# A change to a kernel

A Trainium2 kernel in raw Bass. Each change is traced through the code before it is run; then its result is given, and at the end why.

## The inputs

The reference program's inputs, by name, type and shape:

~~~text
L0_attn_x: float32 [8, 512, 256]
L0_attn_sf_w: float32 [256, 256]
L0_attn_sf_b: float32 [256]
L0_attn_mask: float32 [256, 256]
L0_attn_wq: float32 [256, 256]
L0_attn_bq: float32 [256]
L0_attn_wk: float32 [256, 256]
L0_attn_bk: float32 [256]
L0_attn_wv: float32 [256, 256]
L0_attn_bv: float32 [256]
L0_attn_wo: float32 [256, 256]
L0_attn_bo: float32 [256]
L0_attn_ff1_w: float32 [1024, 256]
L0_attn_ff1_b: float32 [1024]
L0_attn_ff2_w: float32 [256, 1024]
L0_attn_ff2_b: float32 [256]
L0_attn_g1: float32 [256]
L0_attn_b1: float32 [256]
L0_attn_g2: float32 [256]
L0_attn_b2: float32 [256]
L0_attn_g3: float32 [256]
L0_attn_b3: float32 [256]
L0_ffn_centroids: float32 [8, 256]
L0_ffn_ln_g: float32 [8, 256]
L0_ffn_ln_b: float32 [8, 256]
L0_ffn_w1: float32 [8, 1024, 256]
L0_ffn_b1: float32 [8, 1024]
L0_ffn_w2: float32 [8, 256, 1024]
L0_ffn_b2: float32 [8, 256]
~~~

## The kernel

This version passes the check below. Parts that the changes do not touch are left out, as marked.

~~~python
from contextlib import ExitStack
import concourse.bass as bass
from concourse import mybir
ALU = mybir.AluOpType
ACT = mybir.ActivationFunctionType
AX = mybir.AxisListType
F32 = mybir.dt.float32
BF16 = mybir.dt.bfloat16
I32 = mybir.dt.int32
U32 = mybir.dt.uint32
P = 128
NB, S, H = 8, 512, 256
NT = S // P
KD = H // P
NH, D = 16, 16
FF = 4 * H
FM = FF // P
NG = 4
GPAIRS = NH // 8
STEPS = 5 * GPAIRS
NE = 8
N_TOK = NB * S
# ... lines 23 to 30 stand in the diff
NCON = C_DESC + 2 * NT * NE + NT
NSLC = NE * 32 + NE * NE + N_SLOT * NE + N_SLOT
E_G, E_B, E_B1, E_B2 = 0, 2, 4, 12
EW = 12 + H
PIECES = (((0, 0, 0),), ((0, 3, 0), (0, 1, 128)), ((0, 2, 0), (1, 2, 256)), ((1, 0, 0),), ((1, 3, 0), (1, 1, 128)))
# ... lines 36 to 41 stand in the diff
        self.n = 0
    def up(self):
        self.n += 1
        return self.n
def build(nc, x, sfw, sfm, wq, wk, wv, wo, ff1, ff2, cent, rows, cols, consts, slotc, w1, w2, epack, out):
# ... lines 47 to 75 stand in the diff
    desc8 = con[:, C_DESC:C_DESC + NT * NE].rearrange("p (t e) -> p t e", t=NT)
    ebase = con[:, C_DESC + NT * NE:C_DESC + NT * NE + NE]
    tok0 = con[:, NCON - NT:NCON]
    sfT = sb("sfT", [P, KD, H])
    wqk = sb("wqk", [P, 2, KD, H])
    wqT, wkT = wqk[:, 0, :, :], wqk[:, 1, :, :]
    slc = wqk[0:1, :, :, :].rearrange("p a k h -> p (a k h)")[:, 0:NSLC]
    tmp = sfT[0:1, :, :].rearrange("p k h -> p (k h)")[:, 0:N_SLOT * NE]
    wvT = sb("wvT", [P, KD, H])
    woT = sb("woT", [P, KD, H])
    ff1T = sb("ff1T", [P, KD, FF])
    ff2T = sb("ff2T", [P, FM, H])
    centT = sb("centT", [P, KD, NE])
    col = sb("col", [P, NCOL])
    bkm = sb("bkm", [P, KD, 2])
    triu_b = sb("triu_b", [P, P], BF16)
# ... lines 92 to 103 stand in the diff
    qT = parts["qT"].rearrange("p (k s) -> p k s", k=KD)
    kT = parts["kT"].rearrange("p (k g s) -> p k g s", k=KD, g=2)
    vA = parts["vA"].rearrange("p (t h c) -> p t h c", t=NT, h=NH)
    att = parts["att"].rearrange("p (b f s) -> p b f s", b=2, f=4)
    nT = parts["nT"].rearrange("p (g q c) -> p g q c", g=2, c=32)
    nD = parts["nD"].rearrange("p (q c) -> p q c", c=32)
    ctxT = parts["ctxT"].rearrange("p (k s) -> p k s", k=KD)
    avg = att[:, 0, 0, 0:P]
    b1b = att[:, 0, 1, 0:KD * P].rearrange("p (k q) -> p k q", k=KD)
    warm = att[:, 1, 0, :]
    x2 = sb("x2", [P, NT, H])
    den = sb("den", [P, 2, S // 32])
    rden = sb("rden", [P, 2, S // 32])
    xh = sb("xh", [P, NT, H])
    xT = sb("xT", [P, KD, S])
    xT3 = sb("xT3", [P, KD, S])
    hT = sb("hT", [P, FM, S])
    sfM = hT[:, 0, :].rearrange("p (k h) -> p k h", k=KD)
    sfG = hT[:, 1, :].rearrange("p (k h) -> p k h", k=KD)
    zrow = hT[:, 2, 0:XW]
    r2 = sb("r2", [P, NT, H])
    x4 = sb("x4", [P, NT, XW])
    x4T = xT
    xT0 = xT
# ... lines 128 to 130 left out
    base = sb("base", [P, NE])
# ... lines 132 to 135 left out
    toki = sb("toki", [P, NT], I32)
    cnt, til, end = sb("cnt", [1, NE]), sb("til", [1, NE]), sb("end", [1, NE])
    stats = {w: sb(f"st_{w}", [P, NT, 6]) for w in NORMS}
    mv = {w: sb(f"mv_{w}", [P, NT, 2]) for w in NORMS}
    rstd = {w: sb(f"rs_{w}", [P, NT]) for w in NORMS}
    nmean = sb("nmean", [P, NT])
    neg1 = sb("neg1", [P, NT])
# ... lines 143 to 151 stand in the diff
    s_rs = {w: sem(f"s_rs_{w}") for w in NORMS}
    s_nm0, s_nm = sem("s_nm0"), sem("s_nm")
    s_xh = {w: sem(f"s_xh_{w}") for w in NORMS}
    s_T = {w: sem(f"s_T_{w}") for w in NORMS}
    s_Te = {w: sem(f"s_Te_{w}") for w in NORMS}
# ... lines 157 to 160 left out
    s_s, s_sd, s_sa, s_av = sem("s_s"), sem("s_sd"), sem("s_sa"), sem("s_av")
    s_nT = sem("s_nT")
# ... lines 163 to 166 left out
    h_var, h_eps, h_rs, h_xh, h_T, h_Te = (sem(f"h_{n}") for n in ("var", "eps", "rs", "xh", "T", "Te"))
    s_dve = sem("s_dve")
    def row(k):
        return rowb[:, k, :].unsqueeze(1).broadcast_to([P, NT, H])
# ... lines 171 to 174 left out
    def pe_keep_warm(eng, bank, count):
        for _ in range(count):
            eng.matmul(ps[:, bank, :], ident, con[:, 0:512], start=True, stop=True)
    def pe_transposes(eng, src, banks, done):
        for kd in range(KD):
# ... lines 180 to 182 left out
    def pe_start(eng):
        eng.wait_ge(s_warm, 1)
        for _ in range(6):
            eng.matmul(ps[:, 7, :], warm[:, 0:P], warm, start=True, stop=True)
        eng.wait_ge(s_load_c, 16)
        for kd in range(KD):
            pe_x_T(eng, 0, kd, 4 + kd)
        eng.wait_ge(s_sfg, 2)
        for kd in range(KD):
            eng.matmul(ps[:, 1, 0:H], b1b[:, kd, :], sfT[:, kd, :], start=kd == 0, stop=kd == KD - 1)
        for kd in range(KD):
            last = eng.matmul(ps[:, 0, 0:H], avg, sfG[:, kd, :], start=kd == 0, stop=kd == KD - 1)
        last.then_inc(s_sfc, 1)
        for _ in range(2):
            eng.matmul(ps[:, 7, :], warm[:, 0:P], warm, start=True, stop=True)
    def pe_x_T(eng, b, kd, bank):
        eng.wait_ge(s_x, 16 * (b + 1))
        if b:
            eng.wait_ge(s_nT, NG * b - 1)
# ... lines 202 to 206 left out
    def pe_sf(eng, b):
        if b == 0:
            eng.wait_ge(s_const, 1)
# ... lines 210 to 223 left out
        for kd, ready in ((0, s_Te["ln2"]), (1, s_Td["ln2"])):
# ... lines 225 to 293 left out
        for kd in range(KD):
# ... lines 295 to 328 left out
        for kd in range(KD):
# ... lines 330 to 337 left out
        last = pe_affinity_tiles(eng, (2 * h, 2 * h + 1))
# ... lines 339 to 380 left out
    def pe_program(eng):
        pe_start(eng)
        pe_sf(eng, 0)
        pe_keep_warm(eng, 7, 5)
        pe_ln2_T(eng, 0)
        for b in range(NB):
            if b == 1:
                eng.wait_ge(s_load_f, 3 * 16)
            pe_batch(eng, b)
        f = NB - 1
        pe_keep_warm(eng, 0, 4)
        pe_ln3_T(eng, f)
        for k in range(2 * FM):
            if k == 2:
                pe_ln4_T(eng, f - 1)
            if k == 4:
                pe_affinity(eng, f - 1)
            if k == 7:
                pe_rank(eng, f - 1)
            if k == 2 * FM - 2:
                pe_half_T(eng, 0)
            pe_unit(eng, f, k)
        pe_affinity_half(eng, f, 0)
        pe_keep_warm(eng, 0, 3)
        pe_half_T(eng, 1)
        pe_affinity_half(eng, f, 1)
        pe_rank(eng, f)
# ... lines 408 to 431 left out
        for kd in range(KD):
# ... lines 433 to 446 left out
        for kd in range(KD):
# ... lines 448 to 496 left out
        eng.scalar_tensor_tensor(out=o, in0=i, scalar=0.0, in1=m, op0=ALU.max, op1=ALU.mult).then_inc(s_sd, 1)
# ... lines 498 to 558 left out
    def dve_rank(eng, g):
        eng.wait_ge(s_rk, g + 1)
        r = ps[:, 5, 64:64 + (NT + 1) * NE].rearrange("p (t e) -> p t e", e=NE)
        eng.tensor_tensor(posf[:, :, :], r[:, 0:NT, :], base[:, :].unsqueeze(1).broadcast_to([P, NT, NE]),
                          ALU.add).then_inc(s_dve, 1)
        eng.wait_ge(s_dve, dve.up())
        eng.tensor_tensor(base[:, :], r[:, NT, :], base[:, :], ALU.add)
        eng.tensor_tensor(posf[:, :, :], posf[:, :, :], oh[:, 1:NT + 1, :], ALU.mult).then_inc(s_dve, 1)
        eng.wait_ge(s_dve, dve.up())
        eng.tensor_reduce(pos1[:, :], posf[:, :, :], AX.X, ALU.add).then_inc(s_dve, 1)
        eng.wait_ge(s_dve, dve.up())
        for t in range(NT):
            eng.wait_ge(s_scat[t], 16 * (g + 1))
        eng.tensor_copy(posi[:, :], pos1[:, :])
        eng.tensor_copy(toki[:, :], tokf[:, :]).then_inc(s_dve, 1)
        eng.wait_ge(s_dve, dve.up())
        eng.tensor_scalar(tokf[:, :], tokf[:, :], float(S), None, ALU.add).then_inc(s_pos, 1)
        eng.wait_ge(s_pos, g + 2)
    def dve_norm_half(eng, b, h, last):
        last.then_inc(s_dve, 1)
        eng.wait_ge(s_dve, dve.up())
# ... lines 580 to 582 left out
        if h == 0:
            eng.wait_ge(s_xstore, 16 * b)
# ... lines 585 to 626 left out
        dve_ln3(eng, b)
    def dve_slot_table(eng):
        eng.wait_ge(s_slc, 16)
        o = 0
        k128 = slc[:, o:o + NE * 32].rearrange("p (e k) -> p e k", e=NE)
# ... lines 632 to 644 stand in the diff
        t8 = tmp[:, 0:NE * NE].rearrange("p (e f) -> p e f", e=NE)
        eng.tensor_tensor(t8, til[:, :].unsqueeze(1).broadcast_to([1, NE, NE]), le, ALU.mult).then_inc(s_dve, 1)
# ... lines 647 to 654 stand in the diff
        eng.wait_ge(s_dve, dve.up())
        eng.tensor_tensor(ind, ind, eb, ALU.mult).then_inc(s_dve, 1)
        eng.wait_ge(s_dve, dve.up())
        eng.tensor_reduce(tabf[:, 1, :], ind, AX.X, ALU.max).then_inc(s_dve, 1)
# ... lines 659 to 665 stand in the diff
        eng.wait_ge(s_dve, dve.up())
        eng.tensor_scalar(tabf[:, 1, :], tabf[:, 1, :], float(NE * N_TOK), None, ALU.min).then_inc(s_dve, 1)
# ... lines 668 to 674 stand in the diff
        eng.wait_ge(s_tab, 1)
    def dve_program(eng):
        dve_start(eng)
        dve_ln1_stats(eng, 0)
        dve_first_constants(eng)
        dve_mean_var(eng, "ln2", dve_add_sf(eng, 0))
        dve_ln2(eng, 0)
        dve_ln2_T(eng, 0)
        for b in range(NB):
            dve_batch(eng, b)
        f = NB - 1
        dve_ln3_T(eng, f)
        dve_ln4_T(eng, f - 1)
        dve_affinity(eng, f - 1)
        dve_rank(eng, f - 1)
        dve_norm_half(eng, f, 0, dve_add_ffn(eng, f, 0))
        dve_norm_half(eng, f, 1, dve_add_ffn(eng, f, 1))
        dve_affinity(eng, f)
        dve_rank(eng, f)
        dve_slot_table(eng)
    def act_x_T(eng, b, kd, bank):
# ... lines 696 to 700 left out
        eng.activation(xT0[:, kd, :], ps[:, bank, :], ACT.Copy).then_inc(s_xTe, 1)
    def act_ln2_T(eng, b):
        eng.wait_ge(s_T["ln2"], 2 * b + 1)
        eng.wait_ge(s_sf, 2 * b + 2)
        eng.activation(xT[:, 0, :], ps[:, 0, :], ACT.Identity, bias=col[:, C_B2:C_B2 + 1],
                       scale=col[:, C_G2:C_G2 + 1]).then_inc(s_Te["ln2"], 1)
    def act_queries(eng, b):
        if b:
            eng.wait_ge(s_s, STEPS * b)
        else:
            eng.wait_ge(s_const, 3)
        for m in range(KD):
            eng.wait_ge(s_q, 2 * b + m + 1)
            eng.activation(qT[:, m, :], ps[:, 2 + m, :], ACT.Identity,
                           bias=col[:, C_BQ + m:C_BQ + m + 1]).then_inc(s_qe, 1)
    def act_keys(eng, b):
        for m in range(KD):
            eng.wait_ge(s_k, 2 * b + m + 1)
            for par, mask in ((0, C_ME), (1, C_MO)):
                last = eng.activation(kT[:, m, par, :], ps[:, 4 + m, :], ACT.Identity, bias=bkm[:, m, par:par + 1],
                                      scale=col[:, mask:mask + 1])
            last.then_inc(s_ke, 1)
    def act_ln3_T(eng, b):
        eng.wait_ge(s_T["ln3"], 2 * b + 1)
        if b:
            eng.wait_ge(s_f1, FM * b)
        eng.activation(xT3[:, 0, :], ps[:, 6, :], ACT.Identity, bias=col[:, C_B3:C_B3 + 1],
                       scale=col[:, C_G3:C_G3 + 1]).then_inc(s_Te["ln3"], 1)
    def act_ffn1(eng, b, m):
        eng.wait_ge(s_f1, FM * b + m + 1)
        if m == 0:
            eng.wait_ge(s_f2, 2 * b) if b else eng.wait_ge(s_pad, 16)
        eng.activation(hT[:, m, :], ps[:, 6 + m % 2, :], ACT.Relu,
                       bias=col[:, C_F1B + m:C_F1B + m + 1]).then_inc(s_f1e, 1)
    def act_scores(eng, b, n):
        pieces, buf = PIECES[n % 5], n % 2
        eng.wait_ge(s_sd, STEPS * b + n + 1)
        if STEPS * b + n >= 2:
            eng.wait_ge(s_av, STEPS * b + n - 1)
# ... lines 740 to 744 left out
        eng.activation(o, i, ACT.Relu).then_inc(s_sa, 1)
    def act_ln4(eng, g):
# ... lines 747 to 750 left out
        for t in range(NT):
            last = eng.activation(x4[:, t, 0:H], r2[:, t, :], ACT.Identity, bias=nmean[:, t:t + 1],
                                  scale=rstd["ln4"][:, t:t + 1])
# ... lines 754 to 783 left out
    def act_program(eng):
        eng.wait_ge(s_fill, 1)
        eng.activation(spare[:, 3:4], spare[:, 2:3], ACT.Identity)
        act_x_T(eng, 0, 0, 4)
        act_x_T(eng, 0, 1, 5)
        act_ln2_T(eng, 0)
        for b in range(NB):
            act_batch(eng, b)
        f = NB - 1
        act_ln4(eng, f - 1)
        act_ln3_T(eng, f)
        for m in range(FM):
            act_ffn1(eng, f, m)
            if m == 1:
                act_ln4_T(eng, f - 1)
        act_half_T(eng, 0)
        act_half_T(eng, 1)
    def pool_rstd(eng, b, w):
        eng.wait_ge(s_var[w], b + 1)
        eng.tensor_tensor(rstd[w][:, :], mv[w][:, :, 1], eps4[:, 0:NT], ALU.add).then_inc(s_eps[w], 1)
        eng.wait_ge(s_eps[w], b + 1)
        eng.tensor_tensor(rstd[w][:, :], rstd[w][:, :], nhalf[:, 0:NT], ALU.pow).then_inc(s_rs[w], 1)
# ... lines 806 to 810 left out
    def pool_pre_a(eng, b):
# ... lines 812 to 816 left out
        eng.tensor_tensor(x1[:, :, :], xin[:, :, :], row(0), ALU.add).then_inc(s_pa, 1)
    def pool_pre_b(eng, b):
        if b:
            eng.wait_ge(s_r2, b)
        eng.tensor_tensor(xkf[:, :, :], xin[:, :, :], row(2), ALU.add).then_inc(s_pb, 1)
    def pool_pre2(eng, b):
# ... lines 823 to 826 left out
        eng.tensor_tensor(x2[:, :, :], x1[:, :, :], row(1), ALU.add).then_inc(s_xb2, 1)
    def pool_scatter_ids(eng, g):
        for t in range(NT):
            eng.wait_ge(s_scat[t], 16 * (g + 1))
        eng.wait_ge(s_pos, g + 2)
        eng.tensor_tensor(spare[:, 3:4], spare[:, 2:3], spare[:, 2:3], ALU.add)
        for t in range(NT):
            eng.indirect_dma_start(out=table, out_offset=bass.IndirectOffsetOnAxis(ap=posi[:, t:t + 1], axis=0),
                                   in_=toki[:, t:t + 1], in_offset=None).then_inc(s_scat[t], 16)
    def pool_residual2(eng, b):
# ... lines 837 to 839 left out
        eng.tensor_tensor(r2[:, :, :], xkf[:, :, :], x2[:, :, :], ALU.add).then_inc(s_r2, 1)
    def pool_half_rstd(eng, h):
        v = rstd["ln4"][:, 2 * h:2 * h + 2]
        eng.wait_ge(h_var, h + 1)
        eng.tensor_tensor(v, mv["ln4"][:, 2 * h:2 * h + 2, 1], eps4[:, 0:2], ALU.add).then_inc(h_eps, 1)
        eng.wait_ge(h_eps, h + 1)
        eng.tensor_tensor(v, v, nhalf[:, 0:2], ALU.pow).then_inc(h_rs, 1)
# ... lines 847 to 862 left out
    def pool_program(eng):
        eng.memset(spare[:, 2:4], 0.0)
        eng.memset(nhalf[:, :], -0.5)
        eng.memset(eps4[:, :], EPS)
        eng.memset(neg1[:, :], -1.0)
        eng.memset(ones_b[:, :], 1.0)
        eng.memset(oh[:, :, :], 0.0)
        eng.memset(x4[:, :, H:XW], 0.0)
        eng.memset(padid[:, :], N_TOK)
        eng.memset(zrow, 0.0).then_inc(s_fill, 1)
        eng.wait_ge(s_fill, 1)
        pool_rstd(eng, 0, "ln1")
        pool_pre_a(eng, 0)
        pool_pre_b(eng, 0)
        pool_rstd(eng, 0, "ln2")
        eng.memset(vA[:, :, :, D + 1:32], 0.0)
        eng.memset(vA[:, :, :, D:D + 1], 1.0).then_inc(s_fill, 1)
        w = (NE + 1) * N_TOK // P // NT
        for t in range(NT):
            eng.dma_start(table.rearrange("(p c) o -> p (c o)", p=P)[:, t * w:(t + 1) * w],
                          padid[:, t * w:(t + 1) * w]).then_inc(s_scat[t], 16)
        for b in range(NB):
            pool_batch(eng, b)
        f = NB - 1
        pool_residual2(eng, f)
        pool_scatter_ids(eng, f - 1)
# ... lines 889 to 896 stand in the diff
            eng.wait_ge(s_pb, b)
            eng.wait_ge(s_var["ln1"], b)
            eng.wait_ge(s_xT, 2 * b)
        eng.dma_start(xin[:, :, :], x[b * S:(b + 1) * S, :].rearrange("(t p) h -> p t h", p=P)).then_inc(s_x, 16)
    def sp_store_x(eng, g):
        eng.wait_ge(s_oh, g + 1)
        eng.dma_start(xs_dram[g * S:(g + 1) * S, :].rearrange("(t p) c -> p t c", p=P),
                      x4[:, :, :]).then_inc(s_xstore, 16)
    def sp_program(eng):
        sp_load_x(eng, 0)
        eng.dma_start(con[:, :], consts).then_inc(s_load_c, 16)
        for d, src in ((sfT[:, :, :], sfw), (sfM[:, :, :], sfm), (col[:, :], cols)):
            eng.dma_start(d, src).then_inc(s_load_s, 16)
        eng.dma_start(rowb[:, :, :], rows).then_inc(s_load, 16)
        for d, src in ((wqT[:, :, :], wq), (wkT[:, :, :], wk), (wvT[:, :, :], wv), (woT[:, :, :], wo)):
            eng.dma_start(d, src).then_inc(s_load_a, 16)
        for d, src in ((ff1T[:, :, :], ff1), (ff2T[:, :, :], ff2), (centT[:, :, :], cent)):
            eng.dma_start(d, src).then_inc(s_load_f, 16)
        eng.wait_ge(s_fill, 1)
        eng.dma_start(xs_dram[N_TOK:N_TOK + P, :], zrow).then_inc(s_pad, 16)
# ... lines 917 to 1107 stand in the diff
        if j:
            eng.wait_ge(p_xTe, j)
        for kd in range(KD):
# ... lines 1111 to 1246 stand in the diff
    from concourse.bass_utils import run_bass_kernel_spmd
    a = {k: np.asarray(v) for k, v in inputs.items()}
    def by_rows(w):
        return np.ascontiguousarray(w.T.reshape(-1, P, w.shape[0]).transpose(1, 0, 2))
# ... lines 1251 to 1254 left out
    half = (np.arange(P) // D % 2)[:, None]
    scale = f32(D ** -0.5)
    cols = np.concatenate([column(a[c + n]) for n in ("g1", "b1", "g2", "b2", "g3", "b3", "bq", "bk", "ff1_b")]
                          + [(half == 0) * scale, (half == 1) * scale], axis=1).astype(f32)
    rows = np.stack([np.broadcast_to(a[c + n], (P, H)) for n in ("sf_b", "bo", "ff2_b", "bv")], axis=1)
    i = np.arange(P)
    e = np.arange(NE)
    consts = np.concatenate([
        np.eye(P), i[:, None] < i[None, :], i[:, None] <= np.arange(S)[None, :],
        np.broadcast_to(np.tile(NE - e, NT), (P, NT * NE)), np.broadcast_to(np.tile(e * N_TOK, NT), (P, NT * NE)),
        i[:, None] + P * np.arange(NT)[None, :]], axis=1).astype(f32)
    slotc = np.concatenate([np.tile(P * np.arange(32), NE), np.tril(np.ones((NE, NE))).ravel(),
                            np.repeat(np.arange(N_SLOT), NE), np.arange(N_SLOT)])[None, :].astype(f32)
    f = "L0_ffn_"
    w1 = np.concatenate([by_rows(w).reshape(P, -1) for w in a[f + "w1"]], axis=0)
    w2 = np.concatenate([by_rows(w).reshape(P, -1) for w in a[f + "w2"]], axis=0)
    epack = np.concatenate([np.concatenate([column(a[f + "ln_g"][k]), column(a[f + "ln_b"][k]),
                                            column(a[f + "b1"][k]), np.broadcast_to(a[f + "b2"][k], (P, H))], axis=1)
                            for k in range(NE)], axis=0)
    arrays = dict(x=a[c + "x"].reshape(N_TOK, H), sfw=by_rows(a[c + "sf_w"]), sfm=by_rows(a[c + "mask"]),
                  wq=by_rows(a[c + "wq"]), wk=by_rows(a[c + "wk"]), wv=by_rows(a[c + "wv"]), wo=by_rows(a[c + "wo"]),
                  ff1=by_rows(a[c + "ff1_w"]), ff2=by_rows(a[c + "ff2_w"]), cent=by_rows(a[f + "centroids"]),
                  rows=rows, cols=cols, consts=consts, slotc=slotc, w1=w1, w2=w2, epack=epack)
# ... lines 1278 to 1287 left out
~~~

## The check

Each version is built for the chip and then run in the instruction-level simulator with its race detector on. The run must end, and the outputs must be finite and agree with the reference within bounds. A version can fail by a data race, a semaphore race, a deadlock, NaN or inf, wrong values, a read of memory that it has not written, or a refusal by the build. The simulator fills memory that was never written with NaN and refuses most reads of bytes that still belong to an earlier tile. The race detector takes semaphore waits and drains, with what follows from them, as order. Queue order serves between TensorE's matmuls and transposes, except in the row-tile case below; on another engine it does not order a compute instruction's write after an earlier compute instruction's read, whatever the distance. It also counts as data races, when nothing orders them, two engines on one PSUM bank and 32-partition quadrant, reads included; two matmuls from different row tiles of one tiling mode into one bank and quadrant; and two Pool instructions in which different Q7 cores both read or both write the same 16 partitions, the cores being counted from each operand's start partition. A wait on an engine's compute instruction covers its earlier compute instructions. Most reads of SBUF or PSUM bytes last written under another tensor's name are refused, padding included.

## Change 1, to the kernel above

~~~diff
--- before.py
+++ after.py
@@ -23,8 +23,8 @@
 N_SLOT = (N_TOK + NE * (P - 1)) // P
 XW = H + 4
 EPS = 1e-5
-UN = 3
-assert N_SLOT % UN == 0
+UN, XN, EN = 3, 6, 4
+N_DYN = N_SLOT - NE
 C_G1, C_B1, C_G2, C_B2, C_G3, C_B3, C_BQ, C_BK, C_F1B, C_ME, C_MO = 0, 2, 4, 6, 8, 10, 12, 14, 16, 24, 25
 NCOL = 26
 C_DESC = 2 * P + S
@@ -36,6 +36,7 @@
 FIRST = ((0, 0), (1, 2))
 LAST = ((0, 2), (1, 1))
 UNITS = ((0,), (1, 2), (3, 4), (5,), (6, 7), (8, 9), (10, 11), (12,), (13,), (14,))
+N_ARENA = 16128
 NORMS = ("ln1", "ln2", "ln3", "ln4")
 class Count:
     def __init__(self):
@@ -47,29 +48,52 @@
     xs_dram = nc.dram_tensor("token_store", (N_TOK + P, XW), F32, kind="Internal").ap()
     table = nc.dram_tensor("slot_table", ((NE + 1) * N_TOK, 1), I32, kind="Internal").ap()
     with ExitStack() as ctx:
-        def sb(name, shape, dt=F32, stack=ctx):
-            return stack.enter_context(nc.sbuf_tensor(name, shape, dt))
+        def sb(name, shape, dt=F32):
+            return ctx.enter_context(nc.sbuf_tensor(name, shape, dt))
         def sem(name):
             return ctx.enter_context(nc.semaphore(name))
         ps = ctx.enter_context(nc.psum_tensor("ps", [P, 8, 512], F32))
-        w1_sb = sb("w1_sb", [P, NE * KD * FF])
-        arena = sb("arena", [P, NE * FM * H])
+        w2_sb = sb("w2_sb", [P, NE * FM * H])
+        arena = sb("arena", [P, N_ARENA])
+        w1_ring = [arena[:, u * KD * FF:(u + 1) * KD * FF] for u in range(UN)]
         con = sb("con", [P, NCON])
         nhalf = sb("nhalf", [P, NT])
         eps4 = sb("eps4", [P, NT])
-        tab = sb("tab", [1, 3 * N_SLOT], I32)
-        tabf = sb("tabf", [1, 3, N_SLOT])
+        tab = sb("tab", [1, 3 * N_DYN], I32)
+        tabf = sb("tabf", [1, 3, N_DYN])
         spare = sb("spare", [P, 4])
-        s_w1, s_w2 = sem("s_w1"), sem("s_w2")
-        with ExitStack() as one:
-            phase_1(nc, sem, lambda name, shape, dt=F32: sb(name, shape, dt, one), ps, w1_sb, arena, con, nhalf,
-                    eps4, tab, tabf, spare, s_w1, s_w2, xs_dram, table, x, sfw, sfm, wq, wk, wv, wo, ff1, ff2, cent,
-                    rows, cols, consts, slotc, w1, w2)
-        with ExitStack() as two:
-            phase_2(nc, sem, lambda name, shape, dt=F32: sb(name, shape, dt, two), ps, w1_sb, arena, con, nhalf,
-                    eps4, tab, spare, s_w1, s_w2, xs_dram, table, epack, out)
-def phase_1(nc, sem, sb, ps, w1_sb, arena, con, nhalf, eps4, tab, tabf, spare, s_w1, s_w2, xs_dram, table, x, sfw,
-            sfm, wq, wk, wv, wo, ff1, ff2, cent, rows, cols, consts, slotc, w1, w2):
+        s_w1 = [sem(f"s_w1{u}") for u in range(UN)]
+        s_w2, s_xstore, s_pad, s_tab = sem("s_w2"), sem("s_xstore"), sem("s_pad"), sem("s_tab")
+        s_scat = [sem(f"s_scat{t}") for t in range(NT)]
+        sp_1, pool_1, act_1, pe_1, dve_1 = phase_1(
+            nc, sem, sb, ps, w1_ring, w2_sb, arena, con, nhalf, eps4, tab, tabf, spare, s_w1, s_w2, s_xstore, s_pad, s_tab,
+            s_scat, xs_dram, table, x, sfw, sfm, wq, wk, wv, wo, ff1, ff2, cent, rows, cols, consts, slotc, w1, w2)
+        sp_2, pool_2, act_2, pe_2, dve_2 = phase_2(
+            nc, sem, sb, ps, w1_ring, w2_sb, arena, con, nhalf, eps4, tab, spare, s_w1, s_w2, s_xstore, s_pad, s_tab,
+            s_scat, xs_dram, table, w1, epack, out)
+        with nc.Block() as block:
+            @block.sync
+            def _(eng):
+                sp_1(eng)
+                sp_2(eng)
+            @block.gpsimd
+            def _(eng):
+                pool_1(eng)
+                pool_2(eng)
+            @block.scalar
+            def _(eng):
+                act_1(eng)
+                act_2(eng)
+            @block.tensor
+            def _(eng):
+                pe_1(eng)
+                pe_2(eng)
+            @block.vector
+            def _(eng):
+                dve_1(eng)
+                dve_2(eng)
+def phase_1(nc, sem, sb, ps, w1_ring, w2_sb, arena, con, nhalf, eps4, tab, tabf, spare, s_w1, s_w2, s_xstore, s_pad, s_tab,
+            s_scat, xs_dram, table, x, sfw, sfm, wq, wk, wv, wo, ff1, ff2, cent, rows, cols, consts, slotc, w1, w2):
     ident = con[:, 0:P]
     tri_u = con[:, P:2 * P]
     causal = con[:, 2 * P:2 * P + S]
@@ -92,12 +116,12 @@
     ones_b = sb("ones_b", [P, P], BF16)
     padid = sb("padid", [P, (NE + 1) * N_TOK // P], I32)
     parts, at = {}, 0
-    for name, size in (("xin", NT * H), ("xkf", NT * H), ("x1", NT * H), ("qT", KD * S),
-                       ("kT", KD * 2 * S), ("vA", NT * NH * 32), ("att", 2 * 4 * S), ("nT", 2 * S), ("nD", S),
-                       ("ctxT", KD * S), ("tri2", 2 * P), ("rowb", 4 * H)):
+    for name, size in (("kT", KD * 2 * S), ("att", 2 * 4 * S), ("xin", NT * H), ("xkf", NT * H), ("x1", NT * H),
+                       ("qT", KD * S), ("vA", NT * NH * 32), ("nT", 2 * S), ("nD", S), ("ctxT", KD * S),
+                       ("tri2", 2 * P), ("rowb", 4 * H)):
         parts[name] = arena[:, at:at + size]
         at += size
-    assert at <= NE * FM * H
+    assert at == N_ARENA and KD * 2 * S + 2 * 4 * S == UN * KD * FF
     xin, xkf, x1 = (parts[n].rearrange("p (t h) -> p t h", h=H) for n in ("xin", "xkf", "x1"))
     tri2 = parts["tri2"]
     rowb = parts["rowb"].rearrange("p (k h) -> p k h", k=4)
@@ -143,9 +167,8 @@
     s_load_s, s_load, s_load_a, s_load_f = sem("s_load_s"), sem("s_load"), sem("s_load_a"), sem("s_load_f")
     s_load_c = sem("s_load_c")
     s_slc = sem("s_slc")
-    s_x, s_xstore, s_pad = sem("s_x"), sem("s_xstore"), sem("s_pad")
-    s_scat = [sem(f"s_scat{t}") for t in range(NT)]
-    s_warm, s_fill, s_const, s_sfg, s_sfc, s_tab = sem("s_warm"), sem("s_fill"), sem("s_const"), sem("s_sfg"), sem("s_sfc"), sem("s_tab")
+    s_x = sem("s_x")
+    s_warm, s_fill, s_const, s_sfg, s_sfc = (sem(f"s_{n}") for n in ("warm", "fill", "const", "sfg", "sfc"))
     s_pa, s_pb, s_xb2, s_r2 = sem("s_pa"), sem("s_pb"), sem("s_xb2"), sem("s_r2")
     s_var = {w: sem(f"s_var_{w}") for w in NORMS}
     s_eps = {w: sem(f"s_eps_{w}") for w in NORMS}
@@ -632,13 +655,14 @@
         o += NE * 32
         le = slc[:, o:o + NE * NE].rearrange("p (e f) -> p e f", e=NE)
         o += NE * NE
-        jj = slc[:, o:o + N_SLOT * NE].rearrange("p (j e) -> p j e", e=NE)
+        jj = slc[:, o:o + N_DYN * NE].rearrange("p (j e) -> p j e", e=NE)
         o += N_SLOT * NE
-        j1 = slc[:, o:o + N_SLOT]
-        eng.tensor_tensor(cnt[:, :], base[0:1, :], ebase[0:1, :], ALU.subtract).then_inc(s_dve, 1)
-        eng.wait_ge(s_dve, dve.up())
-        t8 = tmp[:, 0:NE * 32].rearrange("p (e k) -> p e k", e=NE)
-        eng.tensor_tensor(t8, cnt[:, :].unsqueeze(2).broadcast_to([1, NE, 32]), k128, ALU.is_gt).then_inc(s_dve, 1)
+        j1 = slc[:, o:o + N_DYN]
+        eng.tensor_tensor(cnt[:, :], base[0:1, :], ebase[0:1, 0:NE], ALU.subtract).then_inc(s_dve, 1)
+        eng.wait_ge(s_dve, dve.up())
+        t8 = tmp[:, 0:NE * 31].rearrange("p (e k) -> p e k", e=NE)
+        eng.tensor_tensor(t8, cnt[:, :].unsqueeze(2).broadcast_to([1, NE, 31]), k128[:, :, 1:32],
+                          ALU.is_gt).then_inc(s_dve, 1)
         eng.wait_ge(s_dve, dve.up())
         eng.tensor_reduce(til[:, :], t8, AX.X, ALU.add).then_inc(s_dve, 1)
         eng.wait_ge(s_dve, dve.up())
@@ -647,8 +671,8 @@
         eng.wait_ge(s_dve, dve.up())
         eng.tensor_reduce(end[:, :], t8, AX.X, ALU.add).then_inc(s_dve, 1)
         eng.wait_ge(s_dve, dve.up())
-        ind = tmp[:, 0:N_SLOT * NE].rearrange("p (j e) -> p j e", e=NE)
-        eb = end[:, :].unsqueeze(1).broadcast_to([1, N_SLOT, NE])
+        ind = tmp[:, 0:N_DYN * NE].rearrange("p (j e) -> p j e", e=NE)
+        eb = end[:, :].unsqueeze(1).broadcast_to([1, N_DYN, NE])
         eng.tensor_tensor(ind, eb, jj, ALU.is_le).then_inc(s_dve, 1)
         eng.wait_ge(s_dve, dve.up())
         eng.tensor_reduce(tabf[:, 0, :], ind, AX.X, ALU.add).then_inc(s_dve, 1)
@@ -659,7 +683,7 @@
         eng.wait_ge(s_dve, dve.up())
         eng.tensor_tensor(tabf[:, 1, :], j1, tabf[:, 1, :], ALU.subtract).then_inc(s_dve, 1)
         eng.wait_ge(s_dve, dve.up())
-        eng.tensor_scalar(tabf[:, 1, :], tabf[:, 1, :], float(P), None, ALU.mult).then_inc(s_dve, 1)
+        eng.tensor_scalar(tabf[:, 1, :], tabf[:, 1, :], 1.0, float(P), ALU.add, ALU.mult).then_inc(s_dve, 1)
         eng.wait_ge(s_dve, dve.up())
         eng.scalar_tensor_tensor(out=tabf[:, 1, :], in0=tabf[:, 0, :], scalar=float(N_TOK), in1=tabf[:, 1, :],
                                  op0=ALU.mult, op1=ALU.add).then_inc(s_dve, 1)
@@ -668,7 +692,7 @@
         eng.wait_ge(s_dve, dve.up())
         eng.tensor_scalar(tabf[:, 2, :], tabf[:, 0, :], float(NE - 1), float(P), ALU.min, ALU.mult).then_inc(s_dve, 1)
         eng.wait_ge(s_dve, dve.up())
-        eng.tensor_scalar(tabf[:, 0, :], tabf[:, 0, :], float(NE - 1), float(KD * FF), ALU.min,
+        eng.tensor_scalar(tabf[:, 0, :], tabf[:, 0, :], float(NE - 1), float(FM * H), ALU.min,
                           ALU.mult).then_inc(s_dve, 1)
         eng.wait_ge(s_dve, dve.up())
         eng.tensor_copy(tab[:, :], tabf[:, :, :].rearrange("p a j -> p (a j)")).then_inc(s_tab, 1)
@@ -889,8 +913,6 @@
         pool_half_rstd(eng, 0)
         pool_half_rstd(eng, 1)
         pool_scatter_ids(eng, f)
-        for t in range(NT):
-            eng.wait_ge(s_scat[t], 16 * (NB + 1))
     def sp_load_x(eng, b):
         if b:
             eng.wait_ge(s_pa, b)
@@ -917,191 +939,161 @@
         for b in range(NB):
             if b < NB - 1:
                 sp_load_x(eng, b + 1)
-            eng.dma_start(w1_sb[:, b * KD * FF:(b + 1) * KD * FF], w1[b * P:(b + 1) * P, :]).then_inc(s_w1, 16)
+            eng.dma_start(w2_sb[:, b * FM * H:(b + 1) * FM * H], w2[b * P:(b + 1) * P, :]).then_inc(s_w2, 16)
             if b >= 2:
                 sp_store_x(eng, b - 2)
         eng.wait_ge(s_k, 2 * NB)
         eng.dma_start(slc, slotc).then_inc(s_slc, 16)
+        sp_store_x(eng, NB - 2)
+        eng.wait_ge(s_av, STEPS * NB)
+        for u in range(UN):
+            eng.dma_start(w1_ring[u], w1[u * P:(u + 1) * P, :]).then_inc(s_w1[u], 16)
         eng.wait_ge(s_wo, 2 * NB)
-        eng.wait_ge(s_nT, NG * NB)
         eng.wait_ge(s_xb2, NB)
         eng.wait_ge(s_r2, NB)
-        for e in range(NE):
-            eng.dma_start(arena[:, e * FM * H:(e + 1) * FM * H], w2[e * P:(e + 1) * P, :]).then_inc(s_w2, 16)
-        sp_store_x(eng, NB - 2)
         sp_store_x(eng, NB - 1)
-        eng.wait_ge(s_xstore, 16 * NB)
-        eng.wait_ge(s_pad, 16)
-    with nc.Block() as block:
-        @block.sync
-        def _(eng):
-            sp_program(eng)
-        @block.gpsimd
-        def _(eng):
-            pool_program(eng)
-        @block.scalar
-        def _(eng):
-            act_program(eng)
-        @block.tensor
-        def _(eng):
-            pe_program(eng)
-        @block.vector
-        def _(eng):
-            dve_program(eng)
-def phase_2(nc, sem, sb, ps, w1_sb, w2_sb, con, nhalf, eps4, tab, spare, s_w1, s_w2, xs_dram, table, epack, out):
+    return sp_program, pool_program, act_program, pe_program, dve_program
+def phase_2(nc, sem, sb, ps, w1_ring, w2_sb, arena, con, nhalf, eps4, tab, spare, s_w1, s_w2, s_xstore, s_pad, s_tab,
+            s_scat, xs_dram, table, w1, epack, out):
     ident = con[:, 0:P]
     R = range(UN)
-    ids = [sb(f"ids{u}", [P, 1], I32) for u in R]
-    zero = sb("zero", [P, 1], I32)
-    carry = sb("carry", [P, UN])
-    ids2 = [sb(f"ids2{u}", [P, 1], I32) for u in R]
-    ep = [sb(f"ep{u}", [P, EW]) for u in R]
-    xg = [sb(f"xg{u}", [P, XW]) for u in R]
-    xx = [sb(f"xx{u}", [P, H]) for u in R]
+    ids = sb("ids", [P, N_SLOT], I32)
+    tiles, at = {}, UN * KD * FF
+    for name, size, ring in (("ep", EW, EN), ("xg", XW, XN), ("xx", H, UN), ("xh", H, UN), ("xT", KD * P, UN),
+                             ("hT", FM * P, UN), ("rr", H, UN), ("oo", H, UN)):
+        tiles[name] = [arena[:, at + u * size:at + (u + 1) * size] for u in range(ring)]
+        at += ring * size
+    assert at <= N_ARENA
+    ep, xg, xx, xh, rr, oo = (tiles[n] for n in ("ep", "xg", "xx", "xh", "rr", "oo"))
+    xT = [v.rearrange("p (k s) -> p k s", k=KD) for v in tiles["xT"]]
+    hT = [v.rearrange("p (f s) -> p f s", f=FM) for v in tiles["hT"]]
     ex = [sb(f"ex{u}", [P, 1]) for u in R]
     al = [sb(f"al{u}", [P, 1]) for u in R]
-    xh = [sb(f"exh{u}", [P, H]) for u in R]
-    xT = [sb(f"exT{u}", [P, KD, P]) for u in R]
-    hs = [sb(f"hs{u}", [P, FF]) for u in R]
-    hT = [sb(f"ehT{u}", [P, FM, P]) for u in R]
-    rr = [sb(f"rr{u}", [P, H]) for u in R]
-    oo = [sb(f"oo{u}", [P, H]) for u in R]
     st = [[sb(f"est{k}{u}", [P, 6]) for u in R] for k in range(2)]
     mv = [[sb(f"emv{k}{u}", [P, 2]) for u in R] for k in range(2)]
     rs = [[sb(f"ers{k}{u}", [P, 1]) for u in R] for k in range(2)]
-    s_zero = sem("s_zero")
-    d_ids = [sem(f"d_ids{u}") for u in R]
-    d_ep = [sem(f"d_ep{u}") for u in R]
-    d_xg = [sem(f"d_xg{u}") for u in R]
+    d_ids = [sem(f"d_ids{u}") for u in range(XN)]
+    d_ep = [sem(f"d_ep{u}") for u in range(EN)]
+    d_xg = [sem(f"d_xg{u}") for u in range(XN)]
     d_out = [sem(f"d_out{u}") for u in R]
-    p_ids2, p_ex, p_xx, p_e1, p_al = (sem(f"p_{n}") for n in ("ids2", "ex", "xx", "e1", "al"))
+    p_ex, p_xx, p_e1, p_al = (sem(f"p_{n}") for n in ("ex", "xx", "e1", "al"))
     p_var, p_eps, p_rs, p_st = ([sem(f"p_{n}{k}") for k in range(2)] for n in ("var", "eps", "rs", "st"))
-    p_xh, p_xT, p_xTe, p_l1, p_l1a, p_l1d = (sem(f"p_{n}") for n in ("xh", "xT", "xTe", "l1", "l1a", "l1d"))
-    p_hT, p_hTa, p_hTd, p_l2, p_y, p_r, p_o = (sem(f"p_{n}") for n in ("hT", "hTa", "hTd", "l2", "y", "r", "o"))
-    def turn(j):
-        return 16 * (j // UN + 1)
+    p_xh, p_xT, p_xTe, p_l1a, p_l1d = (sem(f"p_{n}") for n in ("xh", "xT", "xTe", "l1a", "l1d"))
+    p_hTa, p_hTd, p_l2, p_y, p_r, p_o = (sem(f"p_{n}") for n in ("hTa", "hTd", "l2", "y", "r", "o"))
+    def turn(j, ring=UN):
+        return 16 * (j // ring + 1)
     def sp_ids(eng, j):
+        if j < NE:
+            at = j * N_TOK
+        else:
+            at = eng.value_load(tab[0:1, j - NE + N_DYN:j - NE + N_DYN + 1], min_val=0, max_val=NE * N_TOK)
+        eng.dma_start(ids[:, j:j + 1], table[bass.ds(at, P), :]).then_inc(d_ids[j % XN], 16)
+    def expert_row(eng, j):
+        if j < NE:
+            return j * P
+        return eng.value_load(tab[0:1, j - NE + 2 * N_DYN:j - NE + 2 * N_DYN + 1], min_val=0, max_val=(NE - 1) * P)
+    def sp_ep(eng, j, row):
+        if j >= EN:
+            eng.wait_ge(p_y, j - EN + 1)
+            eng.wait_ge(p_hTa, j - EN + 1)
+        eng.dma_start(ep[j % EN], epack[bass.ds(row, P), :]).then_inc(d_ep[j % EN], 16)
+    def sp_w1(eng, j, row):
         u = j % UN
-        if j >= UN:
-            eng.wait_ge(p_ids2, j - UN + 1)
-            eng.wait_ge(d_xg[u], turn(j - UN))
-        at = eng.value_load(tab[0:1, j + N_SLOT:j + N_SLOT + 1], min_val=0, max_val=NE * N_TOK)
-        eng.dma_start(ids[u][:, :], table[bass.ds(at, P), :]).then_inc(d_ids[u], 16)
-    def sp_ep(eng, j):
-        u = j % UN
-        if j >= UN:
-            eng.wait_ge(p_y, j - UN + 1)
-            eng.wait_ge(p_hTa, j - UN + 1)
-        at = eng.value_load(tab[0:1, j + 2 * N_SLOT:j + 2 * N_SLOT + 1], min_val=0, max_val=(NE - 1) * P)
-        eng.dma_start(ep[u][:, :], epack[bass.ds(at, P), :]).then_inc(d_ep[u], 16)
+        eng.wait_ge(p_l1d, j - UN + 1)
+        eng.dma_start(w1_ring[u], w1[bass.ds(row, P), :]).then_inc(s_w1[u], 16)
     def sp_program(eng):
-        for j in range(3):
+        for j in range(EN):
+            sp_ep(eng, j, j * P)
+        for t in range(NT):
+            eng.wait_ge(s_scat[t], 16 * (NB + 1))
+        for j in range(XN):
             sp_ids(eng, j)
-        for j in range(2):
-            sp_ep(eng, j)
-        for j in range(N_SLOT):
-            if j + 3 < N_SLOT:
-                sp_ids(eng, j + 3)
-            if j + 2 < N_SLOT:
-                sp_ep(eng, j + 2)
+        eng.wait_ge(s_tab, 1)
+        for j in range(UN, N_SLOT):
+            row = expert_row(eng, j)
+            if j + UN < N_SLOT:
+                if j + UN >= 2 * XN:
+                    eng.wait_ge(d_xg[(j + UN) % XN], turn(j + UN - XN, XN))
+                sp_ids(eng, j + UN)
+            sp_w1(eng, j, row)
+            if j >= EN:
+                sp_ep(eng, j, row)
     def pool_gather(eng, j):
-        u = j % UN
-        eng.wait_ge(d_ids[u], turn(j))
-        if j >= UN:
-            eng.wait_ge(p_xh, j - UN + 1)
-            eng.wait_ge(p_xx, j - UN + 1)
-        eng.tensor_tensor(carry[:, u:u + 1], spare[:, 2:3], spare[:, 2:3], ALU.add)
-        eng.indirect_dma_start(out=xg[u][:, :], out_offset=None, in_=xs_dram,
-                               in_offset=bass.IndirectOffsetOnAxis(ap=ids[u][:, :], axis=0)).then_inc(d_xg[u], 16)
+        u = j % XN
+        eng.wait_ge(d_ids[u], turn(j, XN))
+        if j >= XN:
+            eng.wait_ge(p_xh, j - XN + 1)
+            eng.wait_ge(p_xx, j - XN + 1)
+        eng.indirect_dma_start(out=xg[u], out_offset=None, in_=xs_dram,
+                               in_offset=bass.IndirectOffsetOnAxis(ap=ids[:, j:j + 1], axis=0)).then_inc(d_xg[u], 16)
     def pool_rstd(eng, j, k):
         u = j % UN
         eng.wait_ge(p_var[k], j + 1)
         eng.tensor_tensor(rs[k][u][:, :], mv[k][u][:, 1:2], eps4[:, 0:1], ALU.add).then_inc(p_eps[k], 1)
         eng.wait_ge(p_eps[k], j + 1)
         eng.tensor_tensor(rs[k][u][:, :], rs[k][u][:, :], nhalf[:, 0:1], ALU.pow).then_inc(p_rs[k], 1)
-    def pool_keep_ids(eng, j):
-        u = j % UN
-        if j >= UN:
-            eng.wait_ge(d_out[u], turn(j - UN))
-        else:
-            eng.wait_ge(d_ids[u], turn(j))
-        eng.tensor_tensor(ids2[u][:, :], ids[u][:, :], zero[:, :], ALU.add).then_inc(p_ids2, 1)
     def pool_scatter(eng, j):
         u = j % UN
         eng.wait_ge(p_o, j + 1)
-        eng.tensor_tensor(spare[:, 3:4], spare[:, 2:3], spare[:, 2:3], ALU.add)
-        eng.indirect_dma_start(out=out, out_offset=bass.IndirectOffsetOnAxis(ap=ids2[u][:, :], axis=0),
-                               in_=oo[u][:, :], in_offset=None, bounds_check=N_TOK - 1,
+        eng.indirect_dma_start(out=out, out_offset=bass.IndirectOffsetOnAxis(ap=ids[:, j:j + 1], axis=0),
+                               in_=oo[u], in_offset=None, bounds_check=N_TOK - 1,
                                oob_is_err=False).then_inc(d_out[u], 16)
     def pool_program(eng):
-        eng.memset(zero[:, :], 0).then_inc(s_zero, 1)
-        eng.wait_ge(s_zero, 1)
-        for j in range(3):
+        eng.wait_ge(s_xstore, 16 * NB)
+        eng.wait_ge(s_pad, 16)
+        for j in range(4):
             pool_gather(eng, j)
         pool_rstd(eng, 0, 0)
-        pool_keep_ids(eng, 0)
         pool_rstd(eng, 1, 0)
-        for j in range(N_SLOT):
-            if j and j + 1 < N_SLOT:
-                pool_rstd(eng, j + 1, 0)
+        for j in range(N_SLOT + 2):
+            if j + 4 < N_SLOT:
+                pool_gather(eng, j + 4)
+            if j >= 2:
+                pool_rstd(eng, j - 2, 1)
+            if j + 2 < N_SLOT:
+                pool_rstd(eng, j + 2, 0)
             if j >= 2:
                 pool_scatter(eng, j - 2)
-            if j + 3 < N_SLOT:
-                pool_gather(eng, j + 3)
-            if j:
-                pool_rstd(eng, j - 1, 1)
-            if j + 1 < N_SLOT:
-                pool_keep_ids(eng, j + 1)
-        pool_scatter(eng, N_SLOT - 2)
-        pool_rstd(eng, N_SLOT - 1, 1)
-        pool_scatter(eng, N_SLOT - 1)
         for u in R:
             eng.wait_ge(d_out[u], 16 * (N_SLOT // UN))
     def act_norm(eng, j):
         u = j % UN
-        eng.wait_ge(d_xg[u], turn(j))
+        eng.wait_ge(d_xg[j % XN], turn(j, XN))
         if j >= UN:
             eng.wait_ge(p_al, j - UN + 1)
-        eng.activation(ex[u][:, :], xg[u][:, H:H + 1], ACT.Exp, scale=-1.0).then_inc(p_ex, 1)
+        eng.activation(ex[u][:, :], xg[j % XN][:, H:H + 1], ACT.Exp, scale=-1.0).then_inc(p_ex, 1)
         if j >= UN:
             eng.wait_ge(p_r, j - UN + 1)
-        eng.activation(xx[u][:, :], xg[u][:, 0:H], ACT.Copy, scale=2.0).then_inc(p_xx, 1)
+        eng.activation(xx[u], xg[j % XN][:, 0:H], ACT.Copy, scale=2.0).then_inc(p_xx, 1)
     def act_x_T(eng, j):
-        u = j % UN
+        u, c = j % UN, ep[j % EN]
         eng.wait_ge(p_xT, j + 1)
-        eng.wait_ge(d_ep[u], turn(j))
+        eng.wait_ge(d_ep[j % EN], turn(j, EN))
         if j >= UN:
-            eng.wait_ge(p_l1, j - UN + 1)
+            eng.wait_ge(p_l1d, j - UN + 1)
         for kd in range(KD):
             last = eng.activation(xT[u][:, kd, :], ps[:, 6, kd * P:(kd + 1) * P], ACT.Identity,
-                                  bias=ep[u][:, E_B + kd:E_B + kd + 1], scale=ep[u][:, E_G + kd:E_G + kd + 1])
+                                  bias=c[:, E_B + kd:E_B + kd + 1], scale=c[:, E_G + kd:E_G + kd + 1])
         last.then_inc(p_xTe, 1)
-    def act_layer1(eng, j):
+    def act_hidden(eng, j):
         u = j % UN
-        eng.wait_ge(p_l1, j + 1)
-        if j >= UN:
-            eng.wait_ge(p_hT, j - UN + 1)
-        eng.activation(hs[u][:, 0:512], ps[:, 0, :], ACT.Copy).then_inc(p_l1a, 1)
-    def act_hidden_T(eng, j):
-        u = j % UN
-        eng.wait_ge(p_hT, j + 1)
+        eng.wait_ge(p_l1a, j + 1)
         if j >= UN:
             eng.wait_ge(p_l2, j - UN + 1)
         for f in range(4):
-            last = eng.activation(hT[u][:, f, :], ps[:, 2, f * P:(f + 1) * P], ACT.Relu,
-                                  bias=ep[u][:, E_B1 + f:E_B1 + f + 1])
+            last = eng.activation(hT[u][:, f, :], ps[:, 2 * (j % 2), f * P:(f + 1) * P], ACT.Relu,
+                                  bias=ep[j % EN][:, E_B1 + f:E_B1 + f + 1])
         last.then_inc(p_hTa, 1)
     def act_program(eng):
         act_norm(eng, 0)
         act_x_T(eng, 0)
         act_norm(eng, 1)
         for j in range(N_SLOT):
-            act_layer1(eng, j)
-            if j and j + 1 < N_SLOT:
-                act_norm(eng, j + 1)
+            act_hidden(eng, j)
             if j + 1 < N_SLOT:
                 act_x_T(eng, j + 1)
-            act_hidden_T(eng, j)
+            if j + 2 < N_SLOT:
+                act_norm(eng, j + 2)
     def pe_x_T(eng, j):
         u = j % UN
         eng.wait_ge(p_xh, j + 1)
@@ -1111,136 +1103,117 @@
             last = eng.transpose(ps[:, 6, kd * P:(kd + 1) * P], xh[u][:, kd * P:(kd + 1) * P], ident)
         last.then_inc(p_xT, 1)
     def pe_layer1(eng, j):
+        u, b0 = j % UN, 2 * (j % 2)
+        eng.wait_ge(s_w1[u], turn(j))
+        eng.wait_ge(p_xTe, j + 1)
+        for f in range(FM):
+            if j >= 2 and f == 0:
+                eng.wait_ge(p_hTa, j - 1)
+            if j >= 2 and f == 4:
+                eng.wait_ge(p_hTd, j - 1)
+            for kd in range(KD):
+                last = eng.matmul(ps[:, b0 + f // 4, (f % 4) * P:(f % 4 + 1) * P],
+                                  w1_ring[u][:, kd * FF + f * P:kd * FF + (f + 1) * P], xT[u][:, kd, :],
+                                  start=kd == 0, stop=kd == KD - 1)
+            if f == 3:
+                last.then_inc(p_l1a, 1)
+        last.then_inc(p_l1d, 1)
+    def pe_layer2(eng, j, at, then):
         u = j % UN
-        at = eng.value_load(tab[0:1, j:j + 1], min_val=0, max_val=(NE - 1) * KD * FF)
-        eng.wait_ge(p_xTe, j + 1)
-        if j:
-            eng.wait_ge(p_l1a, j)
-            eng.wait_ge(p_l1d, j)
-        for half in range(2):
-            for kd in range(KD):
-                last = eng.matmul(ps[:, half, :], xT[u][:, kd, :], w1_sb[:, bass.ds(at + (kd * FF + half * 512), 512)],
-                                  start=kd == 0, stop=kd == KD - 1)
-        last.then_inc(p_l1, 1)
-    def pe_hidden_T(eng, j):
-        u = j % UN
-        eng.wait_ge(p_l1a, j + 1)
-        eng.wait_ge(p_l1d, j + 1)
-        if j:
-            eng.wait_ge(p_hTa, j)
-            eng.wait_ge(p_hTd, j)
-        for f in range(FM):
-            last = eng.transpose(ps[:, 2 + f // 4, (f % 4) * P:(f % 4 + 1) * P], hs[u][:, f * P:(f + 1) * P], ident)
-        last.then_inc(p_hT, 1)
-    def pe_layer2(eng, j, then):
-        u = j % UN
-        at = eng.value_load(tab[0:1, j:j + 1], min_val=0, max_val=(NE - 1) * FM * H)
         eng.wait_ge(p_hTa, j + 1)
         eng.wait_ge(p_hTd, j + 1)
-        if j:
-            eng.wait_ge(p_y, j)
+        if j >= 2:
+            eng.wait_ge(p_y, j - 1)
         for f in range(FM):
-            if f == FM - 1 and then < N_SLOT:
+            if f == 4 and then < N_SLOT:
                 pe_x_T(eng, then)
-            last = eng.matmul(ps[:, 4, 0:H], hT[u][:, f, :], w2_sb[:, bass.ds(at + f * H, H)], start=f == 0,
+            last = eng.matmul(ps[:, 4 + j % 2, 0:H], hT[u][:, f, :], w2_sb[:, bass.ds(at + f * H, H)], start=f == 0,
                               stop=f == FM - 1)
         last.then_inc(p_l2, 1)
+    def pe_second_weights(eng, j):
+        if j < NE:
+            return j * FM * H
+        return eng.value_load(tab[0:1, j - NE:j - NE + 1], min_val=0, max_val=(NE - 1) * FM * H)
     def pe_program(eng):
-        for _ in range(6):
+        for _ in range(10):
             eng.matmul(ps[:, 7, :], ident, con[:, 0:512], start=True, stop=True)
-        eng.wait_ge(s_w1, 16 * NE)
         eng.wait_ge(s_w2, 16 * NE)
         pe_x_T(eng, 0)
         for j in range(N_SLOT):
+            if j == NE + 1:
+                eng.wait_ge(s_tab, 1)
+            at = pe_second_weights(eng, j - 1) if j else 0
             pe_layer1(eng, j)
             if j:
-                pe_layer2(eng, j - 1, j + 1)
+                pe_layer2(eng, j - 1, at, j + 1)
             else:
                 pe_x_T(eng, 1)
-            pe_hidden_T(eng, j)
-        pe_layer2(eng, N_SLOT - 1, N_SLOT)
+        pe_layer2(eng, N_SLOT - 1, pe_second_weights(eng, N_SLOT - 1), N_SLOT)
     def dve_stats(eng, j, k, src):
         u = j % UN
         eng.bn_stats(st[k][u][:, :], src).then_inc(p_st[k], 1)
         eng.wait_ge(p_st[k], j + 1)
         eng.bn_aggr(mv[k][u][:, :], st[k][u][:, :]).then_inc(p_var[k], 1)
-    def dve_norm(eng, j):
+    def dve_in_stats(eng, j):
+        eng.wait_ge(d_xg[j % XN], turn(j, XN))
+        dve_stats(eng, j, 0, xg[j % XN][:, 0:H])
+    def dve_in_norm(eng, j):
         u = j % UN
-        eng.wait_ge(d_xg[u], turn(j))
-        dve_stats(eng, j, 0, xg[u][:, 0:H])
         eng.wait_ge(p_rs[0], j + 1)
         if j >= UN:
             eng.wait_ge(p_xT, j - UN + 1)
-        eng.tensor_scalar(xh[u][:, :], xg[u][:, 0:H], mv[0][u][:, 0:1], rs[0][u][:, :], ALU.subtract,
+        eng.tensor_scalar(xh[u], xg[j % XN][:, 0:H], mv[0][u][:, 0:1], rs[0][u][:, :], ALU.subtract,
                           ALU.mult).then_inc(p_xh, 1)
+    def dve_alpha(eng, j):
+        u = j % UN
         eng.wait_ge(p_ex, j + 1)
         eng.tensor_scalar(al[u][:, :], ex[u][:, :], 1.0, None, ALU.add).then_inc(p_e1, 1)
         eng.wait_ge(p_e1, j + 1)
         eng.reciprocal(al[u][:, :], al[u][:, :]).then_inc(p_al, 1)
-    def dve_layer1(eng, j):
+    def dve_hidden(eng, j):
         u = j % UN
-        eng.wait_ge(p_l1, j + 1)
-        if j >= UN:
-            eng.wait_ge(p_hT, j - UN + 1)
-        eng.tensor_copy(hs[u][:, 512:1024], ps[:, 1, :]).then_inc(p_l1d, 1)
-    def dve_hidden_T(eng, j):
-        u = j % UN
-        eng.wait_ge(p_hT, j + 1)
-        eng.wait_ge(d_ep[u], turn(j))
+        eng.wait_ge(p_l1d, j + 1)
+        eng.wait_ge(d_ep[j % EN], turn(j, EN))
         if j >= UN:
             eng.wait_ge(p_l2, j - UN + 1)
         for f in range(4, FM):
-            last = eng.tensor_scalar(hT[u][:, f, :], ps[:, 3, (f - 4) * P:(f - 3) * P], ep[u][:, E_B1 + f:E_B1 + f + 1],
-                                     0.0, ALU.add, ALU.max)
+            last = eng.tensor_scalar(hT[u][:, f, :], ps[:, 2 * (j % 2) + 1, (f - 4) * P:(f - 3) * P],
+                                     ep[j % EN][:, E_B1 + f:E_B1 + f + 1], 0.0, ALU.add, ALU.max)
         last.then_inc(p_hTd, 1)
-    def dve_layer2(eng, j):
+    def dve_out_stats(eng, j):
         u = j % UN
         eng.wait_ge(p_l2, j + 1)
-        eng.tensor_tensor(rr[u][:, :], ps[:, 4, 0:H], ep[u][:, E_B2:E_B2 + H], ALU.add).then_inc(p_y, 1)
-    def dve_finish(eng, j):
-        u = j % UN
+        eng.tensor_tensor(rr[u], ps[:, 4 + j % 2, 0:H], ep[j % EN][:, E_B2:E_B2 + H], ALU.add).then_inc(p_y, 1)
         eng.wait_ge(p_xx, j + 1)
         eng.wait_ge(p_al, j + 1)
         eng.wait_ge(p_y, j + 1)
-        eng.scalar_tensor_tensor(out=rr[u][:, :], in0=rr[u][:, :], scalar=al[u][:, :], in1=xx[u][:, :], op0=ALU.mult,
+        eng.scalar_tensor_tensor(out=rr[u], in0=rr[u], scalar=al[u][:, :], in1=xx[u], op0=ALU.mult,
                                  op1=ALU.add).then_inc(p_r, 1)
         eng.wait_ge(p_r, j + 1)
-        dve_stats(eng, j, 1, rr[u][:, :])
+        dve_stats(eng, j, 1, rr[u])
+    def dve_out_norm(eng, j):
+        u = j % UN
         eng.wait_ge(p_rs[1], j + 1)
         if j >= UN:
             eng.wait_ge(d_out[u], turn(j - UN))
-        eng.tensor_scalar(oo[u][:, :], rr[u][:, :], mv[1][u][:, 0:1], rs[1][u][:, :], ALU.subtract,
-                          ALU.mult).then_inc(p_o, 1)
+        eng.tensor_scalar(oo[u], rr[u], mv[1][u][:, 0:1], rs[1][u][:, :], ALU.subtract, ALU.mult).then_inc(p_o, 1)
     def dve_program(eng):
-        dve_norm(eng, 0)
-        dve_norm(eng, 1)
-        for j in range(N_SLOT):
-            dve_layer1(eng, j)
-            if j and j + 1 < N_SLOT:
-                dve_norm(eng, j + 1)
-            if j:
-                dve_layer2(eng, j - 1)
-            dve_hidden_T(eng, j)
-            if j:
-                dve_finish(eng, j - 1)
-        dve_layer2(eng, N_SLOT - 1)
-        dve_finish(eng, N_SLOT - 1)
-    with nc.Block() as block:
-        @block.sync
-        def _(eng):
-            sp_program(eng)
-        @block.gpsimd
-        def _(eng):
-            pool_program(eng)
-        @block.scalar
-        def _(eng):
-            act_program(eng)
-        @block.tensor
-        def _(eng):
-            pe_program(eng)
-        @block.vector
-        def _(eng):
-            dve_program(eng)
+        dve_in_stats(eng, 0)
+        dve_in_norm(eng, 0)
+        dve_in_stats(eng, 1)
+        for j in range(N_SLOT + 2):
+            if j >= 2:
+                dve_out_stats(eng, j - 2)
+            if j + 1 < N_SLOT:
+                dve_in_norm(eng, j + 1)
+            if j + 2 < N_SLOT:
+                dve_in_stats(eng, j + 2)
+            if j < N_SLOT:
+                dve_alpha(eng, j)
+                dve_hidden(eng, j)
+            if j >= 2:
+                dve_out_norm(eng, j - 2)
+    return sp_program, pool_program, act_program, pe_program, dve_program
 def kernel(**inputs):
     import numpy as np
     import concourse.bacc as bacc
~~~

### Trace

1. Hunks in order.
- Constants: `UN, XN, EN = 3, 6, 4`, `N_DYN = N_SLOT - NE`, `N_ARENA = 16128`.
- `build`: one Block. `w2_sb` is resident, W1 streams through `w1_ring` in `arena`, `tab`/`tabf` shrink, and several semaphores become shared.
- `parts`: new order, `kT` and `att` first.
- `dve_slot_table`: 31 dynamic slots.
- Pool phase 1: final `s_scat` waits go.
- SP phase 1: w2 loads, then w1 ring loads after `s_av`; the `s_nT`, `s_xstore` and `s_pad` waits leave.
- Phase 2: `ids` becomes 39 columns. There are six `d_ids`/`d_xg`, four `d_ep` and three `s_w1`. Layer 1 alternates banks 0/1 and 2/3, layer 2 banks 4/5, transposes use 6, warm-up 7.

2. Sizes. N_SLOT = (4096+1016)//128 = 39, N_DYN = 31. Phase 1 arena: kT 0-2048, att 2048-6144, xin to 7168, xkf to 8192, x1 to 9216, qT to 10240, vA to 12288, nT to 13312, nD to 13824, ctxT to 14848, tri2 to 15104, rowb to 16128. The assertion holds and the ring is 3*2048 = 6144. Phase 2 adds 1072+1560+768+768+768+3072+768+768 = 9544, ending at 15688. It fits.

3. SBUF space. The arena loses 256 words, 1024 bytes. `tab` and `tabf` lose 96 bytes each. New persistent tensors: `ids` 160 bytes and 24 small ones of at most 32 bytes, 928 in all. Against the phase 1 peak this is -288 bytes, and `w2_sb` equals the old `w1_sb` (16384 words). No growth.

4. Does the ring overwrite live `kT` or `att`? SP has `eng.wait_ge(s_av, STEPS * NB)`, value 80. The last AV matmul follows all score matmuls on PE, and a wait on it covers them. ACT and DVE wrote `att` before that matmul. Closed.

5. Do ep, xg and the rest overwrite live phase 1 parts? SP waits `s_wo` 16, `s_xb2` 8 and `s_r2` 8 before `sp_ep`. Gathers wait `d_ids`, issued by SP after those waits; ACT and DVE writes follow `d_xg`. The chain reaches each tile.

6. DRAM. SP waits `s_scat[t]` at 144 before reading `table`: one init and eight scatters, 9*16. Pool waits `s_xstore` 128 and `s_pad` 16 before gathering. The removed waits have moved, not vanished.

7. Slot table. `k128[:, :, 1:32]` holds 128..3968, so `til` counts tiles beyond the first. For n nonempty experts the extra is at most floor((4096-n)/128) = 31. The address is expert*4096 + (tile+1)*128, capped at 32768, a pad region of `table`. `tmp` needs 248 of 312. An empty expert's static slot reads pads, row 4096, zeroed by `zrow`; the output scatter drops it by bounds. Values agree. `tab[j-NE+N_DYN]` and `tab[j-NE+2*N_DYN]` match the flattening; PE waits `s_tab` at j = 9, before slot 8's load.

8. PSUM across the seam. PE warms bank 7 with no wait. The printed ffn1 reader of bank 7 is earlier than FFN 2; the half-transpose banks are left out, but their evacuation feeds the affinity that precedes rank. `dve_rank` reads bank 5; PE first writes it in layer2(1) after `p_hTd` 2, which DVE raises after `dve_rank`. Bank 6 waits `p_xh`, bank 4 `p_hTd`. No printed conflict.

9. Phase 2 buffers. Layer1(j), j >= 2, waits `p_hTa` j-1 before f = 0 and `p_hTd` j-1 before f = 4, so each bank pair is drained. `mv[0][u]` rewritten by in_stats(j) follows hidden(j-3), whose `p_l1d` wait implies in_norm(j-3). `mv[1]` and `rr` follow out_norm(j-1)'s `p_rs[1]` wait, behind Pool's scatter(j-3), which waited `p_o`; in the tail, scatter(35) precedes rstd(36,1) and so DVE's out_stats(38). `xh`, `xT`, `hT` and `oo` have explicit waits.

10. Progress. DVE iteration 2: out_stats(0) needs layer2(0), whose x_T(2) needs `p_xh` 3 from iteration 1. In_norm(3) needs Pool iteration 1; hidden(2) needs ACT's x_T(2). SP j = 4 waits `p_l1d` 2 and `p_y` 1, both reachable. No cycle found; the last trips drop their guarded calls.

11. Semaphore reuse in the rings. `s_w1[u]`: the next load waits `p_l1d` after PE's wait. `d_ep`: `p_y` and `p_hTa` follow both waiters. `d_xg`: gather j waits `p_xh` and `p_xx` of j-6, and the ids it needs come after SP's own wait. `d_out`: scatter j follows `p_o`. These are ordered.

12. `d_ids[u]`. Pool's gather 0 has `eng.wait_ge(d_ids[0], 16)`. SP issues ids 0..5, waits `s_tab` 1, then at j = 3 takes `if j + UN >= 2 * XN:` with 6 >= 12, false, so it issues `sp_ids(eng, 6)`, which adds 16 to `d_ids[0]`. Does anything order that DMA after Pool's wait on 16? `s_tab` comes from `dve_slot_table`, which depends on no gather. The first `sp_w1` comes after this `sp_ids`. Nothing does.

13. Is the gap only there? ids 7 (j = 4) follows `sp_w1(3)`, which waits `p_l1d` 1; that needs Pool's rstd(0,0), issued after gathers 0..3. ids 10 (j = 7) follows `p_l1d` 4, needing rstd(3,0) after gather 5. So 7..11 are covered, and from 12 the explicit wait acts. Only slot 6 against slot 0 is open.

14. Could queue order save it? Both DMAs are on SP's HWDGE queue, but the Trainium skill's DMA page says completion is not FIFO per issuing engine, and two DMAs in flight sharing one semaphore can fill each other's count. The wait for 16 can be met by a mix of ids 0 and ids 6. `ids[:, 0:1]` might then be read early, but the root is the semaphore.

15. Weighing. Values, space, banks and progress come out clean in the printed lines. The `d_ids[0]` reuse has no ordering path and does not depend on data. A detector that follows waits should report it at the start of phase 2. The remaining doubt is whether it takes same-queue DMA increments as ordered. A semaphore race is expected.

Verdict before the run: it fails with a semaphore race (chance of passing: 27 in 100).

### Result

The version failed with a semaphore race.

~~~text
SemaphoreRace: SP (I-150) increments semaphore 190:d_ids0 from 16 to 32 and is not ordered after Pool (I-1673)'s wait for it >= 16, which can be met by SP (I-143) (incremented it to 16) and also by this update: on hardware the wait may pass after either.
~~~

## Trying a fix

Step 12 found it: SP's I-143 is the ids 0 load, SP's I-150 the ids 6 load that takes `d_ids0` from 16 to 32, and Pool's I-1673 waits in gather 0. The `d_xg` guard must start at slot `XN`, not `2 * XN`.

~~~diff
--- before.py
+++ after.py
@@ -1013,5 +1013,5 @@
             row = expert_row(eng, j)
             if j + UN < N_SLOT:
-                if j + UN >= 2 * XN:
+                if j + UN >= XN:
                     eng.wait_ge(d_xg[(j + UN) % XN], turn(j + UN - XN, XN))
                 sp_ids(eng, j + UN)
~~~

At j = 3 SP now waits `d_xg[0]` at 16; gather 0 raises it after Pool's `d_ids[0]` wait, so ids 6 is ordered. Gather 6 needs ids 6, so the new wait cannot be met by it. Gathers 0 to 5 need only ids 0 to 5, and gathers 4 and 5 precede the layer 1 work SP already awaits, so no cycle appears. A fault hidden at the seam or in left-out lines remains the main risk. Chance of passing: 77 in 100.

The patched version passed the check.

The pass confirms that the new wait orders ids 6 and that no further fault shows in the simulator; the patched version was not run on a chip. The patch cures the fault and gives up only the overlap of ids 6 and 7 with the completion of gathers 0 and 1. From ids 8 on, SP already waits for a `p_y` whose layer 2 contains the `pe_x_T` that needs the gather six slots back. The forecast's "need only ids 0 to 5" is false: `pool_program` first waits on `s_xstore` and `s_pad`, and gathers 4 and 5 also follow `pool_rstd` calls.

## Why change 1 failed

The message applies a rule for waits on at least a count: a further increment is safe when it is ordered after the wait, or after the increments that the wait counted. Here it was ordered after neither. The earlier kernel had such order from `if j >= UN:` on, through waits on `p_ids2` and `d_xg`.

A chip is exposed too (not run). The Trainium skill's DMA page says that two in-flight DMAs sharing a semaphore can fill each other's count. With both in flight, gather 0 could read `ids[:, 0:1]` before all its partitions land.

The trace in hindsight. Step 12 decided it. Step 13 rightly narrows the gap to slot 6, and its explicit wait from slot 12 on holds as well. Step 8 rests partly on left-out lines for bank 7. The result settles the doubt in step 15: two DMAs on SP's queue do not count as ordered increments for the checker. The patched version's pass also supports the clean findings on space, banks, values and progress, in the simulator only.

To carry over. When a ring of DMA semaphores is lengthened and its reuse wait gets a start guard, test the first reuse, slot number equal to the ring size, and name what orders its increment after the consumer's wait on the earlier value, or after the increments that this wait counts. Waits that protect later turns may start one turn of the ring too late.
